# A change to a kernel

A Trainium2 kernel in Tile. Each change is traced through the code before it is run; then its result is given, and at the end why.

## The inputs

From the reference program:

~~~python
kernel_name = 'mk_macaron_d4_jaxref_r8_46a4c3'
~~~

The reference program's inputs, by name, type and shape:

~~~text
L0_attn_x: float32 [2, 1024, 128]
L0_attn_log_A: float32 [128]
L0_attn_B_w: float32 [128, 128]
L0_attn_B_b: float32 [128]
L0_attn_C_w: float32 [128, 128]
L0_attn_C_b: float32 [128]
L0_ffn_cn_w1: float32 [128, 128]
L0_ffn_cn_b1: float32 [128]
L0_ffn_cn_w2: float32 [128, 64]
L0_ffn_cn_b2: float32 [64]
L0_ffn_cn_w3: float32 [64, 32]
L0_ffn_cn_b3: float32 [32]
L0_ffn_cn_w4: float32 [32, 1]
L0_ffn_cn_b4: float32 [1]
L0_ffn_gc_w1: float32 [128, 64]
L0_ffn_gc_b1: float32 [64]
L0_ffn_gc_w2: float32 [64, 32]
L0_ffn_gc_b2: float32 [32]
L0_ffn_gc_w3: float32 [32, 1]
L0_ffn_gc_b3: float32 [1]
L0_ffn_adaptive_range: float32 [1]
L1_attn_Wq: float32 [128, 128]
L1_attn_bq: float32 [128]
L1_attn_Wk: float32 [128, 128]
L1_attn_bk: float32 [128]
L1_attn_Wv: float32 [128, 128]
L1_attn_bv: float32 [128]
L1_attn_Wo: float32 [128, 128]
L1_attn_bo: float32 [128]
L1_ffn_router_w: float32 [128, 8]
L1_ffn_up_w: float32 [7, 128, 512]
L1_ffn_gate_w: float32 [7, 128, 512]
L1_ffn_down_w: float32 [7, 512, 128]
L1_ffn_shared_up_w: float32 [128, 512]
L1_ffn_shared_gate_w: float32 [128, 512]
L1_ffn_shared_down_w: float32 [512, 128]
L2_attn_norm_w: float32 [128]
L2_attn_norm_b: float32 [128]
L2_attn_qkv_w: float32 [384, 128]
L2_attn_qkv_b: float32 [384]
L2_attn_proj_w: float32 [128, 128]
L2_attn_proj_b: float32 [128]
L2_ffn_w1_w: float32 [512, 128]
L2_ffn_w1_s: float32 [512]
L2_ffn_w2_w: float32 [512, 128]
L2_ffn_w2_s: float32 [512]
L2_ffn_h1_w: float32 [512, 512]
L2_ffn_h1_s: float32 [512]
L2_ffn_h2_w: float32 [512, 512]
L2_ffn_h2_s: float32 [512]
L2_ffn_w3_w: float32 [128, 512]
L2_ffn_w3_s: float32 [128]
L3_attn_norm1_w: float32 [128]
L3_attn_norm2_w: float32 [128]
L3_attn_g_wq: float32 [128, 128]
L3_attn_g_kv_down: float32 [128, 32]
L3_attn_g_k_up: float32 [32, 32]
L3_attn_g_v_up: float32 [32, 32]
L3_attn_g_wo: float32 [128, 128]
L3_attn_l_wq: float32 [128, 128]
L3_attn_l_wk: float32 [128, 32]
L3_attn_l_wv: float32 [128, 32]
L3_attn_l_wo: float32 [128, 128]
L3_ffn_Wg: float32 [128, 32]
L3_ffn_W1: float32 [32, 128, 64]
L3_ffn_W2: float32 [32, 64, 128]
L3_ffn_W3: float32 [32, 128, 64]
L3_ffn_Ws1: float32 [128, 128]
L3_ffn_Ws2: float32 [128, 128]
L3_ffn_Ws3: float32 [128, 128]
~~~

## The kernel

This version passes the check below. Parts that the changes do not touch are left out, as marked.

~~~python
from contextlib import ExitStack
import numpy as np
import concourse.bass as bass
import concourse.tile as tile
from concourse import bass_utils, mybir
from concourse.bass import ds, ts
F32 = mybir.dt.float32
F32R = mybir.dt.float32r
BF16 = mybir.dt.bfloat16
I32 = mybir.dt.int32
AF = mybir.ActivationFunctionType
ALU = mybir.AluOpType
# ... lines 13 to 15 left out
T = 2048
NT = 16
D = 128
CH = 4
LN_EPS = 1e-5
NB = 22
# ... lines 22 to 27 stand in the diff
    def add(self, name, a):
        a = np.asarray(a)
        if a.ndim == 1:
            a = a[:, None]
        self.at[name] = (self.n, a.shape[0], a.shape[1])
        self.parts.append(a)
        self.n += a.shape[1]
    def array(self):
        out = np.zeros((128, self.n), np.float32)
        for (o, r, c), a in zip(self.at.values(), self.parts):
            out[:r, o : o + c] = a
        return out
def rep(v, rows=128):
    return np.ascontiguousarray(np.broadcast_to(np.asarray(v).reshape(1, -1), (rows, np.asarray(v).size)))
def host_layout(i):
# ... lines 43 to 74 left out
    packs["pa"] = a
# ... lines 76 to 105 left out
    e.add("nb", f["L2_attn_norm_b"])
    e.add("wqk", f["L2_attn_qkv_w"][:256].T)
    e.add("bqk", rep(f["L2_attn_qkv_b"][:256]))
# ... lines 109 to 133 left out
    n.add("go", f["L3_attn_g_wo"])
    n.add("lqkv", np.concatenate([f["L3_attn_l_wq"][:, hq], f["L3_attn_l_wk"][:, hk], f["L3_attn_l_wv"]], axis=1))
    n.add("lo", f["L3_attn_l_wo"])
    for key, base in (("grope", 1000000.0), ("lrope", 10000.0)):
# ... lines 138 to 141 left out
        n.add(key, cs.reshape(8, 128, 16).transpose(1, 0, 2).reshape(128, 128))
# ... lines 143 to 147 left out
    def hid(w):
# ... lines 149 to 153 left out
    extra = {"ident": np.eye(128, dtype=np.float32), "l1up": cols(up), "l1gate": cols(gate), "l1down": hid(down)}
    extra["l2w"] = np.concatenate(
        [f["L2_ffn_w1_w"].T, f["L2_ffn_w2_w"].T]
        + [hid(np.ascontiguousarray(f[f"L2_ffn_{n}_w"].T)) for n in ("h1", "h2", "w3")],
        axis=1,
    )
    def pairs(w):
        return w.reshape(16, 2, 128, 64).transpose(2, 0, 3, 1).reshape(128, 2048)
    w1, w3 = pairs(f["L3_ffn_W1"]), pairs(f["L3_ffn_W3"])
    w2 = f["L3_ffn_W2"].reshape(16, 2, 64, 128).transpose(2, 1, 0, 3).reshape(128, 2048)
    parts = [w[:, 512 * g : 512 * g + 512] for g in range(4) for w in (w1, w3, w2)]
    extra["l3w"] = np.concatenate(parts + [f["L3_ffn_Ws1"], f["L3_ffn_Ws3"], f["L3_ffn_Ws2"]], axis=1)
    arrays = {n: p.array() for n, p in packs.items()}
# ... lines 167 to 172 stand in the diff
        self.const = self.pool("const", 1)
        self.st = self.pool("st", 4)
        self.lnp = self.pool("lnp", 1)
        self.uid = 0
        self.pool_copy = False
        self.side = self.l1cx = self.l2cx = self.l3cx = self.nacx = self.hl = self.akcx = None
        self.work, self.rest = "left", "right"
    def mark(self, label):
        pass
    def tp(self, name, bufs, **k):
        if k.get("space") is not DRAM:
# ... lines 184 to 187 left out
    def psum(self, shape=(128, 512), dt=F32, tag="ps", bufs=None):
        self.uid += 1
        bufs = self.ps_bufs if bufs is None else bufs
        return self.ps.tile(list(shape), dt, name=f"{tag}_{self.uid}", tag=tag, bufs=bufs)
    def t(self, pool, tag, shape, dt=F32, bufs=None):
        self.uid += 1
        k = {} if bufs is None else {"bufs": bufs}
        return pool.tile(list(shape), dt, name=f"{tag}_{self.uid}", tag=tag, **k)
    def load_pack(self, pool, name, engines=None):
# ... lines 197 to 199 left out
        def get(key):
            o, r, c = self.at[name][key]
            return tl[:r, o : o + c]
        return get
    def setup(self):
        nc = self.nc
        self.X = self.const.tile([128, NT, D], F32, name="X")
        xv = self.ins["x"].rearrange("(t p) d -> p t d", p=128)
        for c in range(CH):
            nc.scalar.dma_start(self.X[:, 4 * c : 4 * c + 4, :], xv[:, 4 * c : 4 * c + 4, :])
        self.ident = self.const.tile([128, 128], F32, name="ident")
        nc.sync.dma_start(self.ident, self.ins["ident"])
    def finish(self):
        ov = self.out.rearrange("(t p) d -> p t d", p=128)
        for c in range(CH):
            self.nc.sync.dma_start(ov[:, 4 * c : 4 * c + 4, :], self.X[:, 4 * c : 4 * c + 4, :])
    def rsqrt_steps(self, v, n, eps, mul=1.0):
        V = self.nc.vector
# ... lines 218 to 240 left out
    def all(self, steps):
        while True:
            try:
                next(steps)
# ... lines 245 to 248 left out
    def ln_steps(self, x, n, out):
        V = self.nc.vector
        st = self.t(self.st, "ln_st", [128, n, 6])
        mv = self.t(self.st, "ln_mv", [128, n, 2])
        for i in range(n):
            yield "V", 202, 0
            V.bn_stats(st[:, i, :], x[:, i, :])
        for i in range(n):
            yield "V", 75, 0
            V.bn_aggr(mv[:, i, :], st[:, i, :])
        r = yield from self.rsqrt_steps(mv[:, :, 1], n, LN_EPS)
        for i in range(n):
            yield "V", 256, 0
            V.tensor_scalar(out[:, i, :], x[:, i, :], mv[:, i, 0:1], r[:, i : i + 1], ALU.subtract, ALU.mult)
    def ln_tok(self, *a):
        self.all(self.ln_steps(*a))
    def timed(self, *streams, spare=()):
        free, now = {}, 0
        live = [[0, next(s, self), s, 0] for s in streams] + [[0, ("P", 0), s, 0] for s in spare]
        while True:
# ... lines 269 to 274 left out
            live = [r for r in live if r[1] is not self]
            if all(r[2] in spare for r in live):
                return
            at, _, i = min((max(r[0], free.get(r[1][0], 0)), r[3], i) for i, r in enumerate(live) if r[1] is not None)
            r = live[i]
            eng, took = r[1][:2]
# ... lines 281 to 290 left out
    def ln_T(self, c):
        y = self.t(self.lnp, "ln_y", [128, 4, D])
        self.ln_tok(self.X[:, 4 * c : 4 * c + 4, :], 4, y)
        return self.transposes(y, 4)
    def l0_prep(self, c):
        nc = self.nc
        A = self.A = self.load_pack(c, "pa")
# ... lines 298 to 305 left out
        sg = c.tile([128, 1], F32, name="l0_sg")
# ... lines 307 to 313 left out
    def l0_turned(self, P, b, k, engine="A", sums=None):
        c = 2 * b + k
        ln = self.t(P, f"ln{c}", [128, 4, D])
# ... lines 317 to 321 left out
        self.nc.scalar.activation(y, p, AF.Copy, accum_out=sums)
        return y
    def l0_ffn(self, P, b, k, sh):
        nc, A = self.nc, self.A
        mm = nc.tensor.matmul
        V, S = nc.vector, nc.scalar
# ... lines 328 to 335 left out
        for cyc in range(3):
            sw = tile("S", [128, 512])
# ... lines 338 to 345 left out
            if cyc == 0 and k == 1:
# ... lines 347 to 354 left out
                g1 = self.t(self.st, "l0_g1", [64, 1])
# ... lines 356 to 396 left out
            base = tile("ln", [128, 4, D]).rearrange("p t d -> p (t d)")
# ... lines 398 to 406 left out
        xs = self.X[:, 4 * c : 4 * c + 4, :].rearrange("p n f -> p (n f)")
        yield "V", 600
        V.scalar_tensor_tensor(xs, p, 0.5, xs, ALU.mult, ALU.add)
    def l0_attn(self, P, b, k, sh):
        nc, A = self.nc, self.A
        mm = nc.tensor.matmul
        c = 2 * b + k
        y = yield from self.l0_turned(P, b, k)
        xs = self.X[:, 4 * c : 4 * c + 4, :]
# ... lines 416 to 432 left out
        xs = xs.rearrange("p n f -> p (n f)")
        yield "V", 600
        nc.vector.tensor_tensor(xs, xs, q, ALU.add)
    def l0(self):
# ... lines 437 to 441 left out
        with self.tp("l0w", 1) as W, self.tp("l0", 1) as P:
# ... lines 443 to 452 left out
            def loads():
                for _ in pre:
                    yield "D", 5000
            E = mybir.EngineType
            with self.tc.manual_schedule(engines={E.PE, E.Activation, E.DVE}):
                self.timed(loads(), *(chunk(b, k) for b in range(2) for k in range(2)))
    def tick(self):
        if self.side is not None and next(self.side, self) is self:
            self.side = None
    def rush(self):
        while self.side is not None:
            self.tick()
# ... lines 465 to 468 left out
    def split(self, hi, lo, src, hi_eng, lo_eng):
        if hi_eng is self.nc.scalar:
            hi_eng.copy(hi, src)
        else:
            hi_eng.tensor_copy(hi, src)
        lo_eng.tensor_tensor(lo, src, hi.bitcast(F32), ALU.subtract)
    def mm3(self, out, wh, wl, xh, xl, start=True, stop=True):
        mm = self.nc.tensor.matmul
        mm(out, wh, xh, start=start, stop=False)
        mm(out, wh, xl, start=False, stop=False)
        mm(out, wl, xh, start=False, stop=stop)
# ... lines 480 to 482 left out
        P = self.l1cx.enter_context(self.tp("l1w", 1, side=side))
# ... lines 484 to 509 left out
        P = self.l1cx.enter_context(self.tp("l1w2", 1, side=side))
# ... lines 511 to 521 left out
    def l1_heads(self, side, keep=2):
        P = self.l1hP = self.l1cx.enter_context(self.tp("l1h", 1, side=side))
        self.lgs = P.tile([128, NT, 8], F32, name="lgs")
        self.hl, self.l1keep = {}, keep
    def l1_head(self, c, tiles=None):
        nc, P = self.nc, self.l1hP
        y, yt = tiles or (self.t(P, "y", [128, 4, D], bufs=1), self.t(P, "yt", [128, 512], bufs=1))
# ... lines 529 to 534 left out
        Q = P if c < self.l1keep else self.l1aP
        yh = Q.tile([128, 512], F32R, name=f"yh{c}")
        yl = Q.tile([128, 512], F32R, name=f"yl{c}")
# ... lines 538 to 547 left out
        self.hl[c] = yh, yl
    def l1_ffn(self, then=None):
        nc = self.nc
        mm = nc.tensor.matmul
        V = nc.vector
# ... lines 553 to 561 left out
        with ExitStack() as cx:
# ... lines 563 to 613 left out
                nb = P1.tile([128, 8], F32, name="nb")
                yield "V", 200
                V.tensor_reduce(nb, cmp, AX.X, ALU.add)
                end = P1.tile([128, 8], F32, name="end")
# ... lines 618 to 688 left out
                src = P1.tile([128, NB], I32, name="src")
# ... lines 690 to 697 left out
                be = P1.tile([1, NB, 7], F32, name="be")
# ... lines 699 to 783 left out
            def turn(j, r, h):
                hp = self.transposes(h, 4)
                ht = self.t(P, "ht", [128, 512])
                nc.scalar.copy(ht, hp)
                return j, r, ht
# ... lines 789 to 807 left out
            def loads():
                for _ in ups:
                    yield "D", 3000
            heads = [self.l1_head(c) for c in range(CH) if c not in hl]
            self.timed(loads(), *heads, route(), spare=(every,))
            got, hid, ready = [fetch(0), fetch(1)], [], []
# ... lines 814 to 850 left out
        P = self.akcx.enter_context(self.tp("ak", 1, side="right"))
# ... lines 852 to 856 left out
    def l1_attn(self):
        nc = self.nc
        mm = nc.tensor.matmul
        V, S = nc.vector, nc.scalar
        S1, S2, AV, PT, LAG = 3, 3, 1, 9, 116
        self.pool_copy = False
        with ExitStack() as cx:
# ... lines 864 to 879 left out
            sg = P1.tile([128, 8, 2, 4, 32], F32, name="stg")
# ... lines 881 to 887 left out
            def qkv(b):
                qk = self.t(P, "qk", [128, 8, 256])
                qks[b] = qk
                vp = vps[b]
                for c in range(2):
                    yp = self.ln_T(2 * b + c)
# ... lines 894 to 922 left out
            def prep(u, parts=1):
                b, g = u // 4, u % 4
                kp = kpads[u % 2]
                src = qks[b].rearrange("p t (w h d) -> p t w h d", w=2, d=8)[:, :, :, 4 * g : 4 * g + 4, :]
# ... lines 927 to 979 left out
            def pass2(u):
# ... lines 981 to 984 left out
                for a in range(2):
                    av = self.psum(tag="av", bufs=AV)
                    end = 512 * a + 512
# ... lines 988 to 1035 left out
            first = (n for u in range(8) for n in pass1(u))
# ... lines 1037 to 1039 left out
            ahead, last, done = (v for it in (q0, p0) for v in it), 0, 0
            while at2 < 8 * 144:
                if at1 < 8 * 144 and at1 - at2 < (30 if at2 < 40 else LAG):
                    u, at = at1 // 144, at1 % 144
                    if at1 == 40 or (at == 0 and u):
                        self.weave(ahead)
                        ahead, last, done = (prep(u + 1) if u < 7 else iter(())), at1, 0
# ... lines 1047 to 1050 left out
                    elif at1 - last >= (10 if done < 6 else 6) and (done < 6 or at > LAG + 8):
                        last = at1
# ... lines 1053 to 1071 left out
        V = self.nc.vector
# ... lines 1073 to 1084 left out
    def proj_tok(self, P, o, t0, w, bias=None, X=None):
# ... lines 1086 to 1088 left out
        nc.scalar.copy(oT, p)
        xs = (self.X if X is None else X)[:, t0 : t0 + 4, :]
        if bias is not None:
            nc.gpsimd.tensor_tensor(xs, xs, bias.unsqueeze(1).to_broadcast([128, 4, 128]), ALU.add)
# ... lines 1093 to 1095 left out
        xf = xs.rearrange("p n f -> p (n f)")
        nc.vector.tensor_tensor(xf, xf, q, ALU.add)
    def feat_out(self, P, yT, c, X=None):
        p = self.transposes(yT.rearrange("p (n f) -> p n f", f=128), 4)
        xs = (self.X if X is None else X)[:, 4 * c : 4 * c + 4, :].rearrange("p n f -> p (n f)")
        self.nc.vector.tensor_tensor(xs, xs, p, ALU.add)
    def l2_first(self, side):
        nc = self.nc
        self.l2cx = ExitStack()
        P = self.l2cx.enter_context(self.tp("l2w", 1, side=side))
        self.H = self.load_pack(P, "ph")
        self.E = self.load_pack(P, "pe")
        s3 = P.tile([128, 1], F32, name="l2s3")
        nc.gpsimd.tensor_scalar(s3, self.H("w3s"), 0.5, None, ALU.mult)
        self.l2s3 = s3
        self.w2 = P.tile([128, 5632], F32R, name="l2W")
        self.ne2 = P.tile([128, 11], F32, name="l2ne")
        self.lossy = P.tile([1, 1], I32, name="l2lossy")
        def steps():
            for i in range(11):
# ... lines 1116 to 1118 left out
                nc.scalar.copy(h, t)
                nc.vector.tensor_tensor(t, t, h.bitcast(F32), ALU.not_equal)
                nc.vector.tensor_reduce(self.ne2[:, i : i + 1], t, AX.X, ALU.max)
                yield
            m = P.tile([128, 1], F32, name="l2m")
            nc.vector.tensor_reduce(m, self.ne2, AX.X, ALU.max)
            p = self.psum()
            nc.tensor.transpose(p[0:1, 0:128], m, self.ident)
            n = P.tile([1, 1], F32, name="l2n")
            nc.vector.tensor_reduce(n, p[0:1, 0:128], AX.X, ALU.max)
            nc.vector.tensor_copy(self.lossy, n)
            yield
        return steps()
    def l2(self):
# ... lines 1133 to 1138 left out
        lossy = nc.values_load(
            self.lossy[0:1, 0:1], min_val=0, max_val=1, skip_runtime_bounds_check_because="the maximum of zeros and ones"
        )
        with self.tc.If(lossy == 0) as cmp:
# ... lines 1143 to 1147 left out
    def l2_arm(self, lossy):
        nc = self.nc
        V, S = nc.vector, nc.scalar
        H = self.H
        with ExitStack() as cx:
            WH, WL = self.w2, None
            if lossy:
                PW = cx.enter_context(self.tp("l2w2", 1, side="right"))
                WL = PW.tile([128, 5632], F32R, name="l2WL")
                for o in range(0, 5632, 512):
                    w = slice(o, o + 512)
                    t = self.t(PW, "t", [128, 512], bufs=2)
                    nc.sync.dma_start(t, self.ins["l2w"][:, w])
# ... lines 1161 to 1251 stand in the diff
        mm = nc.tensor.matmul
        def ps():
            return self.psum(tag="pa", bufs=2)
        hT = self.t(P, "hT", [128, 1024], bufs=1)
        sp = self.psum(tag="sp", bufs=1)
        for c in range(2):
# ... lines 1258 to 1317 stand in the diff
        P = self.l3P = self.l3cx.enter_context(self.tp("l3w", 1, side=side))
        self.M = self.load_pack(P, "pm")
        ltf = P.tile([128, 128], F32, name="ltf")
        nc.gpsimd.memset(ltf, 1.0)
        nc.gpsimd.affine_select(
# ... lines 1323 to 1331 left out
        self.gD = [dp.tile([32, 512], F32, name=f"gates{c}") for c in range(CH)]
        self.routed, self.w3 = {}, {}
# ... lines 1334 to 1337 left out
    def l3_steps(self, P, g):
        nc = self.nc
        H, L, n = self.w3[g]
        for o in range(0, 3 * n, 512):
            w = min(512, 3 * n - o)
            t = self.t(P, "ld", [128, 512], bufs=3)
            nc.sync.dma_start(t[:, :w], self.ins["l3w"][:, 1536 * g + o : 1536 * g + o + w])
            lo = nc.vector if o // 512 % 2 else nc.gpsimd
            self.split(H[:, o : o + w], L[:, o : o + w], t[:, :w], nc.scalar, lo)
            yield
    def l3_room(self, c):
        self.routed[c] = [self.t(self.l3P, f"y{x}", [128, 512], F32R, bufs=2) for x in "hl"]
    def l3_route(self, c, ps, P=None):
        nc, M, P = self.nc, self.M, P or self.l3P
        V, S = nc.vector, nc.scalar
# ... lines 1353 to 1367 stand in the diff
        l3 = lg[:, 0:128].rearrange("p (t e) -> p t e", e=32)
        def sm(tag, shape=(128, 4, 32), dt=F32):
            return self.t(P, tag, list(shape), dt, bufs=1)
# ... lines 1371 to 1420 stand in the diff
    def l3_ffn(self, then=iter(())):
        nc = self.nc
        V, S = nc.vector, nc.scalar
        mm = nc.tensor.matmul
        if not self.l3cx:
            self.l3_first("left")
            self.weave(self.l3_steps(self.l3P, 0))
        with ExitStack() as cx:
            PW = cx.enter_context(self.tp("l3w2", 1, side="left"))
            P = cx.enter_context(self.tp("l3b", 2, side="right"))
            for g in range(1, 5):
                self.l3_room3(PW, g)
            self.side = (v for g in range(1, 5) for v in self.l3_steps(PW, g))
            def weights(e, k):
                H, L, n = self.w3[e // 4]
                w = slice(n * k + 128 * (e % 4), n * k + 128 * (e % 4) + 128)
                return H[:, w], L[:, w]
            acc = {}
            gates = {}
            def gate(n):
                c, e = divmod(n, 17)
                if c < CH and e < 16:
# ... lines 1443 to 1445 left out
            def hidden(c, e):
                yh, yl = self.routed[c]
                h1 = self.psum(tag="h13", bufs=4)
                self.mm3(h1, *weights(e, 0), yh, yl)
                h3 = self.psum(tag="h13", bufs=4)
                self.mm3(h3, *weights(e, 1), yh, yl)
                sg = self.t(P, "sg", [128, 512], bufs=3)
                S.activation(sg, h1, AF.Silu)
                h = self.t(P, "h", [128, 512], bufs=3)
                if e < 16:
                    V.tensor_tensor(sg, sg, gates.pop(17 * c + e), ALU.mult)
                V.tensor_tensor(h, sg, h3, ALU.mult)
                hh = self.t(P, "hh", [128, 512], F32R, bufs=3)
                hl = self.t(P, "hl", [128, 512], F32R, bufs=3)
                self.split(hh, hl, h, S, nc.gpsimd)
                return c, e, hh, hl
            def result(c, e, hh, hl):
                if e == 0:
                    acc[c] = self.psum(tag="acc", bufs=1)
                self.mm3(acc[c], *weights(e, 2), hh, hl, start=(e == 0), stop=(e == 16))
                if e == 16:
                    yT = self.t(P, "yT", [128, 512], bufs=1)
                    S.activation(yT, acc[c], AF.Copy, scale=0.5)
# ... lines 1469 to 1475 stand in the diff
                gate(n)
            lag = []
            for c in range(CH):
                ahead = route(c + 1) if c + 1 < CH and c + 1 not in self.routed else iter(())
                for e in range(17):
                    lag.append(hidden(c, e))
                    gate(17 * c + e + GATES - 1)
                    if len(lag) > 2:
                        result(*lag.pop(0))
                    if e > 2:
                        next(ahead, None)
                    if e % 3 and 17 * c + e > 20:
                        next(then, None)
                    self.tick()
                for _ in ahead:
# ... lines 1491 to 1493 left out
            for _ in then:
# ... lines 1495 to 1497 left out
    def l3_attn_first(self, side):
        nc = self.nc
        V = nc.vector
        self.nacx = ExitStack()
        P = self.naP = self.nacx.enter_context(self.tp("na0", 1, side=side))
        N = self.N = self.load_pack(P, "pn")
        self.sg = P.tile([128, 4, 5, 4, 32], F32, name="sg")
        nc.gpsimd.memset(self.sg, 0.0)
        self.nb = [self.l3_batch(P, 0)]
# ... lines 1507 to 1514 left out
    def l3_batch(self, P, b):
        nc = self.nc
        R = P.tile([128, 8, D], F32, name=f"R{b}")
# ... lines 1518 to 1523 left out
    def l3_heads(self, n, b):
        nc, N, P, sg = self.nc, self.N, self.naP, self.sg
        V, S = nc.vector, nc.scalar
        mm = nc.tensor.matmul
        rope = N("lrope" if n else "grope").rearrange("p (t w d) -> p t w d", t=8, w=2)
        R, kp, vp, qs = self.nb[b]
        def tile(tag, shape):
            return self.t(P, tag, shape, bufs=1)
        for c in range(2):
            r4 = R[:, 4 * c : 4 * c + 4, :]
            if n == 0:
                self.ln_tok(self.X[:, 8 * b + 4 * c : 8 * b + 4 * c + 4, :], 4, r4)
# ... lines 1536 to 1546 left out
            a = tile("a", [128, 4, D])
            V.tensor_tensor(a, r4, rs.unsqueeze(2).to_broadcast([128, 4, D]), ALU.mult)
            yield
            yp = self.transposes(a, 4)
            y = tile("y", [128, 512])
            S.copy(y, yp)
            qk = tile("qk", [128, 4, 160])
            yield
            for i in range(4):
# ... lines 1556 to 1558 left out
                S.copy(vp[:, ti, 0:36].rearrange("p (h d) -> p h d", d=9)[:, :, 0:8], p[:, 160:192].rearrange("p (h d) -> p h d", d=8))
# ... lines 1560 to 1600 left out
    def l3_attn(self):
        nc = self.nc
        V, S = nc.vector, nc.scalar
        mm = nc.tensor.matmul
# ... lines 1605 to 1608 left out
        N = self.N
        with ExitStack() as cx:
# ... lines 1611 to 1626 left out
            def out(n, b, g, av, a):
                ot = ots[n, b]
                self.attn_half(P, av, ot[:, 4 * a : 4 * a + 4], g, V if n == 0 else S)
                if g == 3:
                    R = self.nb[b][0]
                    self.proj_tok(P, ot[:, 4 * a : 4 * a + 4, :], 4 * a, N("lo" if n else "go"), X=R)
                    if n:
                        t0 = 8 * b + 4 * a
                        xs = self.X[:, t0 : t0 + 4, :]
# ... lines 1636 to 1639 left out
            def whole(b, g):
                if g == 0:
                    ots[0, b] = self.t(P, "ot", [128, 8, 128])
                _, kp, _, qs = self.nb[b]
                for a in range(2):
                    av = self.psum(tag="av", bufs=AV)
                    end = 512 * a + 512
                    for kc in range(4 * a + 3, -1, -1):
                        n = min(end - 128 * kc, 512)
                        w = max(n, 256)
                        pts = []
                        for j in range(4):
                            p = self.psum(tag="s2", bufs=S2)
                            mm(p[:, 0:w], kp[:, g, 128 * kc : 128 * kc + 128], qs[:, j, end - w : end], start=True, stop=True)
                            pt = self.t(P, "pt", [128, 512], bufs=10)
                            S.activation(pt[:, 0:n], p[:, w - n : w], AF.Exp, scale=sc)
# ... lines 1656 to 1665 left out
                            pts.append(pt)
# ... lines 1667 to 1669 left out
                        owed.append(
# ... lines 1671 to 1674 left out
                    owed.append(lambda av=av, a=a: out(0, b, g, av, a))
            def near(b, g):
                if g == 0:
                    ots[1, b] = self.t(P, "ot", [128, 8, 128])
                _, kp, _, qs = self.nb[b]
                avs = {}
                for kc in range(7, -1, -1):
# ... lines 1682 to 1687 left out
                    for jj in range(2):
# ... lines 1689 to 1698 left out
                        S.activation(half, p.rearrange("p (w q) -> p w q", w=2)[:, :, o : o + n], AF.Exp, scale=sc)
# ... lines 1700 to 1706 left out
                    for a in (1, 0):
                        lo, hi = max(q0, 512 * a), min(512 * a + 512, q0 + n)
                        if lo < hi:
                            owed.append(
# ... lines 1711 to 1714 left out
                        if kc == 3 * a:
                            owed.append(lambda av=avs[a], a=a: out(1, b, g, av, a))
            def beside(main, it, every):
                for k, _ in enumerate(main):
                    if k % every == every - 1:
                        next(it, None)
                    self.tick()
                for _ in it:
                    pass
            S2, AV, KEEP = 4, 2, 2
            beside((v for g in range(4) for v in whole(0, g)), self.l3_heads(0, 1), 7)
            settle()
            beside((v for g in range(4) for v in whole(1, g)), self.l3_heads(1, 0), 7)
            settle()
            beside((v for g in range(4) for v in near(0, g)), self.l3_heads(1, 1), 2)
# ... lines 1730 to 1736 stand in the diff
        self.nacx.close()
        self.nacx = None
STAGES = ["l0", "l1_ffn", "l1_attn", "l1_ffn2", "l2", "l3_ffn1", "l3_attn", "l3_ffn"]
def build(tc, ins, out, at, stages=None):
    with ExitStack() as ctx:
        net = Net(tc, ctx, ins, out, at)
        net.setup()
        for s in STAGES if stages is None else stages:
            with net.tp("ps", 1, space=PSUM) as net.ps:
                net.ps_bufs = {"l1_attn": 1, "l2": 5, "l3_ffn": 3, "l3_ffn1": 3, "l3_attn": 2}.get(s, 8)
# ... lines 1747 to 1751 left out
def kernel(**inputs):
    import concourse.bacc as bacc
    from concourse.bass_utils import run_bass_kernel_spmd
    arrays, at = host_layout(inputs)
# ... lines 1756 to 1761 left out
    out = nc.dram_tensor("out_0_dram", (T, D), F32, kind="ExternalOutput").ap()
    with tile.TileContext(nc) as tc:
        build(tc, ins, out, at)
    r = run_bass_kernel_spmd(nc, [feeds], core_ids=[0])
    return r.results[0]["out_0_dram"].reshape(np.asarray(inputs["L0_attn_x"]).shape)
~~~

## The check

Each version is built for the chip and then run in the instruction-level simulator with its race detector on. The run must end, and the outputs must be finite and agree with the reference within bounds. A version can fail by a data race, a semaphore race, a deadlock, NaN or inf, wrong values, a read of memory that it has not written, or a refusal by the build. The simulator fills memory that was never written with NaN and refuses most reads of bytes that still belong to an earlier tile. Tile gives a tile its slot at its first write; tiles of one tag take their slots in the order in which the code first writes them, while other ready work may be reordered; a deadlock over slots is found when the kernel is built.

## Change 1, to the kernel above

~~~diff
--- before.py
+++ after.py
@@ -22,6 +22,7 @@
 LATENCY = 127
 START = 7700, 7700, 11700, 13700
 GATES = 4
+PAIRS = 14
 class Pack:
     def __init__(self):
         self.at, self.parts, self.n = {}, [], 0
@@ -167,6 +168,76 @@
     arrays.update(extra)
     arrays["x"] = f["L0_attn_x"].reshape(T, D)
     return arrays, {n: p.at for n, p in packs.items()}
+class Step:
+    def __init__(self, prio, after, eng=None, ns=0, fn=None, gen=None, take=(), give=()):
+        self.prio, self.after = prio, [a for a in after if a is not None]
+        self.eng, self.ns, self.fn, self.gen, self.take, self.give = eng, ns, fn, gen, take, give
+        self.at = self.end = None
+class Plan:
+    def __init__(self):
+        self.steps, self.prio = [], 0
+    def ring(self, size):
+        return {"size": size, "taken": []}
+    def buffer(self, ring):
+        return {"ring": ring, "readers": 0, "free": None}
+    def add(self, eng, ns, fn, after=(), take=(), give=(), prio=None):
+        for g in give:
+            g["readers"] += 1
+        self.steps.append(Step(self.prio if prio is None else prio, after, eng, ns, fn, None, take, give))
+        return self.steps[-1]
+    def chain(self, gen, after=(), prio=None):
+        self.steps.append(Step(self.prio if prio is None else prio, after, gen=gen))
+        return self.steps[-1]
+    def ready(self, s):
+        if s.at is None:
+            if any(a.end is None for a in s.after):
+                return None
+            s.at = max((a.end + LATENCY for a in s.after), default=0)
+            if s.gen:
+                self.go(s)
+        t = s.at
+        for g in s.take:
+            size, taken = g["ring"]["size"], g["ring"]["taken"]
+            if len(taken) >= size:
+                old = taken[len(taken) - size]["free"]
+                if old is None:
+                    return None
+                t = max(t, old)
+        return t
+    def go(self, s):
+        for n in s.gen:
+            if n is not None:
+                s.eng, s.ns = n[:2]
+                return
+        s.end = s.at
+    def run(self):
+        free = {}
+        while self.steps:
+            best = None
+            for s in self.steps:
+                t = self.ready(s)
+                if t is not None:
+                    key = max(t, free.get(s.eng, 0)), s.prio
+                    if best is None or key < best[0]:
+                        best = key, s
+            assert best is not None, "no step can be taken"
+            (t, _), s = best
+            if s.end is None:
+                end = free[s.eng] = t + s.ns
+                for g in s.take:
+                    g["ring"]["taken"].append(g)
+                if s.gen:
+                    s.at = end + LATENCY
+                    self.go(s)
+                else:
+                    s.fn()
+                    s.end = end
+                for g in s.give:
+                    g["readers"] -= 1
+                    if not g["readers"]:
+                        g["free"] = end
+            if s.end is not None:
+                self.steps.remove(s)
 class Net:
     def __init__(self, tc, ctx, ins, out, at):
         self.tc, self.nc, self.ctx, self.ins, self.out, self.at = tc, tc.nc, ctx, ins, out, at
@@ -1161,91 +1232,143 @@
                     nc.gpsimd.tensor_tensor(WL[:, w], t, WH[:, w].bitcast(F32), ALU.subtract)
             P = cx.enter_context(self.tp("l2b", 2 - lossy, side="left"))
             PA = cx.enter_context(self.tp("l2c", 2 - lossy, side="left"))
-            self.side = self.l3_steps(self.l3P, 0)
-            def hl(src):
-                h = self.t(P, "hh", [128, 512], F32R, bufs=10 - lossy)
-                l = self.t(P, "hl", [128, 512], F32R, bufs=10 - lossy)
-                self.split(h, l, src, V, V)
-                return h, l
-            def part(o, xs, off, stride, ks, n):
-                mm = nc.tensor.matmul
-                for k in ks:
-                    w = slice(off + k * stride, off + k * stride + 128)
-                    xh, xl = xs[k]
-                    mm(o, WH[:, w], xh, start=(k == 0), stop=False)
+            plan = Plan()
+            banks = plan.ring(self.ps_bufs)
+            pairs, fs, sgs = plan.ring(PAIRS - 5 * lossy), plan.ring(3), plan.ring(3)
+            mm = nc.tensor.matmul
+            def bank():
+                return plan.buffer(banks)
+            def take(g):
+                g["tile"] = self.psum()
+                return g["tile"]
+            def pair():
+                return plan.buffer(pairs)
+            def take_pair(g):
+                h, l = (self.t(P, f"h{x}", [128, 512], F32R, bufs=PAIRS - 5 * lossy) for x in "hl")
+                g["tile"] = h, l
+                return h
+            part_ns = 640 if lossy else 427
+            def part(g, x, w, first, last, after, **k):
+                def fn():
+                    o = take(g) if first else g["tile"]
+                    xh, xl = x["tile"]
+                    mm(o, WH[:, w], xh, start=first, stop=False)
                     if lossy:
                         mm(o, WL[:, w], xh, start=False, stop=False)
-                    mm(o, WH[:, w], xl, start=False, stop=(k == n - 1))
-            hid = {}
-            def first(m):
-                yp = self.ln_T(m % CH)
-                y = self.t(P, "y", [128, 512])
-                S.copy(y, yp)
-                xs = [hl(y)]
-                hid[m] = []
+                    mm(o, WH[:, w], xl, start=False, stop=last)
+                return plan.add("P", part_ns, fn, after, take=[g] if first else [], give=[x], **k)
+            def cut(x, f, src, after, give):
+                def fn():
+                    h, l = x["tile"]
+                    V.tensor_tensor(l, src(), h.bitcast(F32), ALU.subtract)
+                return plan.add("V", 600, fn, after, give=give)
+            turned = [None]
+            def col(w):
+                return slice(w, w + 128)
+            def first(m, after):
+                c, ln = m % CH, [None]
+                def norm():
+                    ln[0] = self.t(self.lnp, "ln_y", [128, 4, D])
+                    yield from self.ln_steps(self.X[:, 4 * c : 4 * c + 4, :], 4, ln[0])
+                n = plan.chain(norm(), [after, turned[-1]])
+                g, x = bank(), pair()
+                def turn():
+                    p = take(g)
+                    for i in range(4):
+                        nc.tensor.transpose(p[:, 128 * i : 128 * i + 128], ln[0][:, i, :], self.ident)
+                n = plan.add("P", 430, turn, [n], take=[g])
+                turned.append(n)
+                n = plan.add("A", 570, lambda: S.copy(take_pair(x), g["tile"]), [n], take=[x])
+                n = cut(x, None, lambda: g["tile"], [n], [g])
+                out = []
                 for o in range(4):
-                    g = self.psum()
-                    part(g, xs, 128 * o, 0, (0,), 1)
-                    u = self.psum()
-                    part(u, xs, 512 + 128 * o, 0, (0,), 1)
-                    sg = self.t(P, "sg", [128, 512])
-                    S.activation(sg, g, AF.Silu, scale=H("w1s")[:, o : o + 1])
-                    f = self.t(P, "f", [128, 512], bufs=3)
-                    V.scalar_tensor_tensor(f, u, H("w2s")[:, o : o + 1], sg, ALU.mult, ALU.mult)
-                    hid[m].append(hl(f))
-                    yield
-            def middle(m, nm, off):
-                hs, ns = hid[m], []
-                def end(g, o):
-                    f = self.t(P, "f", [128, 512], bufs=3)
-                    S.activation(f, g, AF.Gelu, scale=H(nm)[:, o : o + 1])
-                    ns.append(hl(f))
-                g0, g1 = self.psum(), self.psum()
-                for o, g in enumerate((g0, g1)):
-                    part(g, hs, off + 128 * o, 512, range(3), 4)
-                    yield
-                for o, g in enumerate((g0, g1)):
-                    part(g, hs, off + 128 * o, 512, (3,), 4)
-                    end(g, o)
-                for o in (2, 3):
-                    g = self.psum()
-                    part(g, hs, off + 128 * o, 512, range(4), 4)
-                    end(g, o)
-                    yield
-                hid[m] = ns
-            def last(m):
-                g = self.psum()
-                part(g, hid[m], 5120, 128, range(4), 4)
-                yo = self.t(P, "yo", [128, 512])
-                S.activation(yo, g, AF.Copy, scale=self.l2s3)
-                yield
-                self.feat_out(P, yo, m % CH)
-                yield
-            def ffns():
-                yield from first(0)
-                for m in range(2 * CH):
-                    yield from middle(m, "h1s", 1024)
-                    yield from middle(m, "h2s", 3072)
-                    if m + 1 < 2 * CH:
-                        yield from first(m + 1)
-                    yield from last(m)
+                    plan.prio += 1
+                    a, b = bank(), bank()
+                    na = part(a, x, col(128 * o), True, True, [n])
+                    nb = part(b, x, col(512 + 128 * o), True, True, [n])
+                    sg, f, y = plan.buffer(sgs), plan.buffer(fs), pair()
+                    def silu(sg=sg, a=a, o=o):
+                        sg["tile"] = self.t(P, "sg", [128, 512], bufs=3)
+                        S.activation(sg["tile"], a["tile"], AF.Tanh, scale=s1[:, o : o + 1])
+                    def gated(sg=sg, a=a):
+                        V.scalar_tensor_tensor(sg["tile"], sg["tile"], 1.0, a["tile"], ALU.add, ALU.mult)
+                    def product(sg=sg, b=b, f=f, o=o):
+                        f["tile"] = self.t(P, "f", [128, 512], bufs=3)
+                        V.scalar_tensor_tensor(f["tile"], b["tile"], s12[:, o : o + 1], sg["tile"], ALU.mult, ALU.mult)
+                    na = plan.add("A", 570, silu, [na], take=[sg])
+                    na = plan.add("V", 660, gated, [na], give=[a])
+                    na = plan.add("V", 660, product, [na, nb], take=[f], give=[b, sg])
+                    na = plan.add("A", 570, lambda y=y, f=f: S.copy(take_pair(y), f["tile"]), [na], take=[y])
+                    out.append((y, cut(y, f, lambda f=f: f["tile"], [na], [f])))
+                return out
+            def middle(hs, nm, off):
+                out = []
+                for o in range(4):
+                    plan.prio += 1
+                    g, n = bank(), None
+                    for k, (x, after) in enumerate(hs):
+                        n = part(g, x, col(off + 128 * o + 512 * k), k == 0, k == 3, [n, after])
+                    f, y = plan.buffer(fs), pair()
+                    def gelu(y=y, g=g, o=o):
+                        S.activation(take_pair(y), g["tile"], AF.Gelu, scale=H(nm)[:, o : o + 1])
+                    def again(f=f, g=g, o=o):
+                        f["tile"] = self.t(P, "f", [128, 512], bufs=3)
+                        S.activation(f["tile"], g["tile"], AF.Gelu, scale=H(nm)[:, o : o + 1])
+                    a = plan.add("A", 570, gelu, [n], take=[y], give=[g])
+                    a = plan.add("A", 570, again, [n, a], take=[f], give=[g])
+                    out.append((y, cut(y, f, lambda f=f: f["tile"], [a], [f])))
+                return out
+            def last(m, hs):
+                g, q, n = bank(), bank(), None
+                plan.prio += 1
+                for k, (x, after) in enumerate(hs):
+                    n = part(g, x, col(5120 + 128 * k), k == 0, k == 3, [n, after])
+                yo = [None]
+                def scaled():
+                    yo[0] = self.t(P, "yo", [128, 512])
+                    S.activation(yo[0], g["tile"], AF.Copy, scale=self.l2s3)
+                def turn():
+                    p = take(q)
+                    for i in range(4):
+                        nc.tensor.transpose(p[:, 128 * i : 128 * i + 128], yo[0][:, 128 * i : 128 * i + 128], self.ident)
+                def add():
+                    c = m % CH
+                    xs = self.X[:, 4 * c : 4 * c + 4, :].rearrange("p n f -> p (n f)")
+                    V.tensor_tensor(xs, xs, q["tile"], ALU.add)
+                n = plan.add("A", 570, scaled, [n], give=[g])
+                n = plan.add("P", 430, turn, [n], take=[q])
+                return plan.add("V", 600, add, [n], give=[q])
+            s1 = self.t(P, "s1", [128, 4])
+            V.tensor_scalar(s1, H("w1s"), 0.5, None, ALU.mult)
+            s12 = self.t(P, "s12", [128, 4])
+            V.tensor_tensor(s12, s1, H("w2s"), ALU.mult)
             def pa():
                 return self.psum(tag="pa", bufs=2)
-            others = {
-                32: self.l2_attn(PA, 0),
-                60: self.l2_attn(PA, 1),
-                74: self.l3_route(0, pa, PA),
-                90: self.l3_route(1, pa, PA),
-            }
-            live = []
-            for n, _ in enumerate(ffns()):
-                if n in others:
-                    live.append(others[n])
-                while live and next(live[0], self) is self:
-                    live.pop(0)
-                self.tick()
-            assert not live
-            self.rush()
+            def loads():
+                for _ in self.l3_steps(self.l3P, 0):
+                    yield "A", 570
+            plan.chain(loads(), prio=1000)
+            ended, attn, route, hs = {}, {}, None, {}
+            for m in range(2 * CH):
+                for k in (m, m + 1):
+                    if k in hs or k == 2 * CH:
+                        continue
+                    plan.prio = 100 * m + (25 if k > m else 0)
+                    hs[k] = first(k, attn[k // 2 - 2] if k >= CH else None)
+                plan.prio = 100 * m + 20
+                x = middle(hs[m], "h1s", 1024)
+                plan.prio += 10
+                x = middle(x, "h2s", 3072)
+                plan.prio += 10
+                n = last(m, x)
+                if m < CH and m % 2:
+                    attn[m // 2] = plan.chain(self.l2_attn(PA, m // 2), [n, prev, attn.get(0)], prio=100 * m + 250)
+                if CH <= m < CH + 2:
+                    route = plan.chain(self.l3_route(m - CH, pa, PA), [n, route, attn[1]], prio=100 * m + 350)
+                prev = n
+            E = mybir.EngineType
+            with self.tc.manual_schedule(engines={E.PE, E.Activation, E.DVE}):
+                plan.run()
     def l2_attn(self, P, b):
         nc, E = self.nc, self.E
         V, S = nc.vector, nc.scalar
@@ -1258,60 +1381,72 @@
             t0 = 8 * b + 4 * c
             xs = self.X[:, t0 : t0 + 4, :]
             u = self.t(P, "u", [128, 4, D])
-            self.ln_tok(xs, 4, u)
-            yield
+            yield from self.ln_steps(xs, 4, u)
             w = self.t(P, "w", [128, 4, D])
-            self.ln_tok(u, 4, w)
+            yield from self.ln_steps(u, 4, w)
             nc.gpsimd.tensor_tensor(xs, xs, u, ALU.add)
-            yield
+            yield "P", 430
             p = ps()
             for i in range(4):
                 nc.tensor.transpose(p[:, i * 128 : i * 128 + 128], w[:, i, :], self.ident)
+            yield "V", 600
             V.tensor_scalar(hT[:, 512 * c : 512 * c + 512], p, E("nw"), E("nb"), ALU.mult, ALU.add)
-            yield
-            for i in range(4):
-                p = ps()
-                mm(p[:, 0:256], hT[:, 512 * c + 128 * i : 512 * c + 128 * i + 128], E("wqk"), start=True, stop=True)
-                qk = self.t(P, "qk", [128, 256], bufs=3)
-                V.tensor_tensor(qk, p[:, 0:256], E("bqk"), ALU.add)
-                if i % 2:
-                    yield
-                n = 4 * c + i
-                mm(sp[:, 0:128], qk[:, 0:128], qk[:, 128:256], start=(n == 0), stop=(n == 7))
-        yield
+            qk = {}
+            for i in range(5):
+                if i < 4:
+                    yield "P", 427, 0
+                    p = ps()
+                    mm(p[:, 0:256], hT[:, 512 * c + 128 * i : 512 * c + 128 * i + 128], E("wqk"), start=True, stop=True)
+                if i > 0:
+                    yield "P", 214, 0
+                    n = 4 * c + i - 1
+                    mm(sp[:, 0:128], qk[i - 1][:, 0:128], qk[i - 1][:, 128:256], start=(n == 0), stop=(n == 7))
+                if i < 4:
+                    yield "V", 330
+                    qk[i] = self.t(P, "qk", [128, 256], bufs=3)
+                    V.tensor_tensor(qk[i], p[:, 0:256], E("bqk"), ALU.add)
         mx = self.t(self.st, "l2mx", [128, 1])
+        yield "V", 200
         V.tensor_reduce(mx, sp[:, 0:128], AX.X, ALU.max)
         nm = self.t(self.st, "l2nm", [128, 1])
+        yield "V", 75
         V.tensor_scalar(nm, mx, -1.0 / 32, None, ALU.mult)
         ex = self.t(P, "ex", [128, 128])
         sm = self.t(self.st, "l2sm", [128, 1])
+        yield "A", 250
         S.activation(ex, sp[:, 0:128], AF.Exp, bias=nm, scale=1.0 / 32, accum_out=sm)
+        yield "V", 75
         V.reciprocal(sm, sm)
+        yield "V", 200
         V.tensor_scalar(ex, ex, sm, None, ALU.mult)
-        yield
+        yield "P", 214
         p = ps()
         mm(p[:, 0:128], ex, E("wp"), start=True, stop=True)
         G = self.t(P, "G", [128, 128])
+        yield "V", 200
         V.tensor_copy(G, p[:, 0:128])
-        yield
+        yield "P", 214
         p = ps()
         mm(p[:, 0:128], E("wv"), G, start=True, stop=True)
         W = self.t(P, "W", [128, 128])
+        yield "V", 200
         V.tensor_copy(W, p[:, 0:128])
+        yield "P", 214
         p = ps()
         mm(p[:, 0:128], E("bv"), G, start=True, stop=True)
         bb = self.t(P, "bb", [128, 128])
+        yield "V", 200
         V.tensor_tensor(bb, p[:, 0:128], E("bp"), ALU.add)
-        yield
         for c in range(2):
             xs = self.X[:, 8 * b + 4 * c : 8 * b + 4 * c + 4, :]
             nc.gpsimd.tensor_tensor(xs, xs, bb.unsqueeze(1).to_broadcast([128, 4, 128]), ALU.add)
+            yield "P", 860
             q = ps()
             for i in range(4):
                 mm(q[:, 128 * i : 128 * i + 128], hT[:, 512 * c + 128 * i : 512 * c + 128 * i + 128], W, start=True, stop=True)
             xf = xs.rearrange("p n f -> p (n f)")
+            yield "V", 600
             V.tensor_tensor(xf, xf, q, ALU.add)
-            yield
     def l3_first(self, side):
         nc = self.nc
         self.l3cx = ExitStack()
@@ -1353,15 +1488,22 @@
         mm = nc.tensor.matmul
         cnt = self.cnt
         yt = self.t(P, "yt", [128, 4, D], bufs=1)
-        self.ln_tok(self.X[:, 4 * c : 4 * c + 4, :], 4, yt)
-        yield
+        yield from self.ln_steps(self.X[:, 4 * c : 4 * c + 4, :], 4, yt)
+        yield None
+        yield "P", 430
         p = ps()
         for i in range(4):
             nc.tensor.transpose(p[:, i * 128 : i * 128 + 128], yt[:, i, :], self.ident)
+        yield "A", 570
         y = self.t(P, "y", [128, 512], bufs=1)
         S.copy(y, p)
-        self.split(*self.routed[c], y, V, V)
-        yield
+        yield "V", 330
+        yh, yl = self.routed[c]
+        V.tensor_copy(yh, y)
+        yield "V", 600
+        V.tensor_tensor(yl, y, yh.bitcast(F32), ALU.subtract)
+        yield None
+        yield "P", 220
         lg = ps()
         for i in range(4):
             mm(lg[:, 32 * i : 32 * i + 32], y[:, 128 * i : 128 * i + 128], M("wg"), start=True, stop=True)
@@ -1371,50 +1513,70 @@
         def bc(a):
             return a.unsqueeze(2).to_broadcast([128, 4, 32])
         mx = sm("mx", (128, 4))
+        yield "V", 200
         V.tensor_reduce(mx, l3, AX.X, ALU.max)
         pr = sm("pr")
+        yield "V", 200
         V.tensor_tensor(pr, l3, bc(mx), ALU.subtract)
+        yield "A", 250
         S.activation(pr, pr, AF.Exp)
-        yield
+        yield None
         sums = sm("sums", (128, 4))
+        yield "V", 200
         V.tensor_reduce(sums, pr, AX.X, ALU.add)
+        yield "V", 75
         V.reciprocal(sums, sums)
+        yield "V", 200
         V.tensor_tensor(pr, pr, bc(sums), ALU.mult)
         top = sm("top", (128, 4, 8))
+        yield "V", 400
         for i in range(4):
             V.max(top[:, i, :], pr[:, i, :])
-        yield
+        yield None
         gt, eq, inc = sm("gt"), sm("eq"), sm("inc")
         v4 = top[:, :, 3:4].to_broadcast([128, 4, 32])
+        yield "V", 200
         V.tensor_tensor(gt, pr, v4, ALU.is_gt)
+        yield "V", 200
         V.tensor_tensor(eq, pr, v4, ALU.is_equal)
         cg = sm("cg", (128, 4))
+        yield "V", 200
         V.tensor_reduce(cg, gt, AX.X, ALU.add)
+        yield "V", 330
         V.tensor_tensor_scan(
             inc.rearrange("p t e -> p (t e)"), M("seg"), eq.rearrange("p t e -> p (t e)"), 0.0, ALU.mult, ALU.add
         )
-        yield
+        yield None
+        yield "V", 200
         V.tensor_tensor(inc, inc, bc(cg), ALU.add)
+        yield "V", 200
         V.scalar_tensor_tensor(eq, inc, 4.0, eq, ALU.is_le, ALU.mult)
         mk = sm("mk", dt=BF16)
+        yield "V", 200
         V.tensor_tensor(mk, gt, eq, ALU.add)
+        yield "V", 400
         for i in range(4):
             n = 4 * c + i
             V.tensor_tensor(cnt[:, n + 1, :], cnt[:, n, :], mk[:, i, :], ALU.add)
-        yield
+        yield None
+        yield "P", 110
         rk = ps()
         mm(rk[:, 0:128], self.lt3, mk.rearrange("p t e -> p (t e)"), start=True, stop=False)
         mm(rk[:, 0:128], self.on3, cnt[:, 4 * c : 4 * c + 4, :].rearrange("p t e -> p (t e)"), start=False, stop=True)
+        yield "V", 200
         V.tensor_tensor(pr, pr, mk, ALU.mult)
+        yield "V", 200
         V.scalar_tensor_tensor(pr, rk[:, 0:128].rearrange("p (t e) -> p t e", e=32), 1024.0, pr, ALU.is_lt, ALU.mult)
-        yield
+        yield None
+        yield "P", 430
         wp = ps()
         for i in range(4):
             nc.tensor.transpose(wp[:32, 128 * i : 128 * i + 128], pr[:, i, :], self.ident)
         wT = self.t(P, "wT", [32, 512], bufs=1)
+        yield "V", 330
         V.tensor_copy(wT, wp[:32, :])
         nc.sync.dma_start(self.gD[c], wT)
-        yield
+        yield None
     def l3_ffn1(self):
         self.l3_attn_first("right")
         self.l3_ffn(self.l3_heads(0, 0))
@@ -1469,7 +1631,7 @@
                     self.feat_out(P, yT, c)
             def route(c):
                 self.l3_room(c)
-                return self.l3_route(c, self.psum)
+                return (v for v in self.l3_route(c, self.psum) if v is None)
             if 0 not in self.routed:
                 self.weave(route(0))
             for n in range(GATES - 1):
@@ -1730,7 +1892,7 @@
             settle()
             for c in range(2):
                 self.l3_room(c)
-            routes = (v for c in range(2) for v in self.l3_route(c, self.psum))
+            routes = (v for c in range(2) for v in self.l3_route(c, self.psum) if v is None)
             beside((v for g in range(4) for v in near(1, g)), routes, 3)
             settle()
             self.rush()
~~~

### Trace

1. The diff, hunk by hunk.
   - `PAIRS = 14` is a new constant.
   - `Step` and `Plan` simulate engine times and emit each step's instructions in simulated order; rings count slots.
   - `l2_arm` drops `hl`, `part`, `first`, `middle`, `last`, `ffns` and rebuilds them as plan steps. Tags are `hh`/`hl` (14 or 9), `sg` and `f` (3), `yo`, `s1`, `s12`, and PSUM tag `ps` (5). Silu becomes Tanh plus arithmetic, and the run sits in `manual_schedule`.
   - `l2_attn` gets timed yields and a reordered qk loop, on tags `pa` (2) and `sp` (1).
   - `l3_route` gets timed yields and `None` yields, with its split written out.
   - The two other callers of `l3_route` filter for `None`.

2. How does `Plan` treat a generator? `ready` calls `go` once the predecessors have ended, which runs code up to the first tuple yield. When the step is picked, `go` runs the next piece. In `l2_attn` the piece before the first tuple only makes tiles. In `l3_steps` it issues the first load and split, which depend on nothing in the arm. An exhausted generator gets `s.end = s.at` and is then removed. No operation is skipped or issued before its predecessors.

3. Is the Silu replacement exact? `s1 = 0.5*w1s`. `silu` writes tanh(s1·a), `gated` makes (tanh+1)·a, and `product` makes b·s12·that with `s12 = s1*w2s`. The result is w1s·a·0.5·(1+tanh(w1s·a/2))·w2s·b, which is silu(w1s·a)·w2s·b. Both `scalar_tensor_tensor` calls take one PSUM tensor and one SBUF tensor, within the one-PSUM-input limit of the Trainium skill's PSUM page. `s1` and `s12` are written on DVE before `plan.run()`.

4. Column offsets. The new `first` uses `col(128 * o)` and `col(512 + 128 * o)`, the middles use `off + 128 * o + 512 * k`, and last uses `5120 + 128 * k`. The old values are 128·o, 512+128·o, off+128·o+k·512 and 5120+k·128. For o=3, k=3, off=3072 both give 4992. Accumulation flags are `k == 0` and `k == 3`, and the parts of one group are chained through `n`. Each group has its own bank, so one group's start cannot clear another's bits.

5. High and low parts. In `middle`, `gelu` writes the F32R high tile and `again` writes the same function of the same bank to `f`; `cut` subtracts. The high tile is written by ACT before `cut`, which follows `[a]`, and the low tile is written by `cut`. Parts wait for `after`, the cut step, so both halves exist. In `first`, the copy and the cut read the same transposed bank. Bank `g` in `first` is given only by `cut`, but the copy comes before it. Loop variables are bound as defaults (`y=y, g=g, o=o`). The unbound `g` and `x` in `first` are never reassigned there.

6. Can a slot be asked for before its release is emitted? A take needs `taken[len(taken) - size]["free"]` set, and that happens only after the last reader's `fn` has run. With 14 pairs, the fifteenth take needs pair 0 free, so every real slot wait points at earlier emitted code. `hl` tiles are first written in cut order, which can differ from `hh` order, but at most 14 pairs are live and a slot comes from the free pool. `sg`, `f` and `ps` use matching ring sizes 3, 3 and 5. Banks are 5 + 2 (`pa`) + 1 (`sp`) = 8.

7. Can the plan itself stop at "no step can be taken"? A middle needs 4 inputs and 4 outputs. The next `first` adds one x and four results: 13 of 14. With 9 pairs in the lossy arm, x0,a..d,x1,e,f,g fill the ring; h reuses x0. The next output needs `a` free, which needs the o=3 group's first part. Groups o=0..3 can stand in four of five banks without any gelu, so `a` can be released. A later `first` may seize a pair or bank in an idle gap. It is ranked by priority only on ties, so this is not excluded by hand. The printed lines show neither a certain block nor a proof against one; it stays a residual risk.

8. Tiles without rings. `ln_y` has one user at a time, because `norm` follows `[after, turned[-1]]` and the turn is the last reader. `yo` is read by a transpose 127 ns after the scaling, while the next `last` lies a whole chunk later in data dependence. At one buffer a reversal would need the turn to starve for that long, and its priority is the lower number. The `st` pool has 4 slots against at most three norm chains at once: one `first`, one attention and one route.

9. Dependences through X.
   - At m=1 the attention waits for `n` (last 1) and `prev` (last 0). At m=3 it waits for last 3, last 2 and `attn[0]`.
   - `first(4)` is added at m=3 with `attn[0]`, `first(5)` at m=4 with `attn[0]`, and `first(6)` at m=5 and `first(7)` at m=6 with `attn[1]`, present since m=3.
   - The routes at m=4 and 5 wait for that chunk's last, the former route and `attn[1]`. This also keeps the `PA` and `pa` tiles with one chain at a time.
   - GpSimd updates of X inside the attention sit between the DVE steps as before, and Tile adds the semaphores.

10. The qk loop. At i=0 it runs a matmul to `p`, then the DVE add to `qk[0]`. At i=2 it runs `p` for 2, then the `sp` matmul n=4c+1 from `qk[1]`, then `qk[2]`. At i=4 only n=4c+3 runs. For c=1, n ends at 7 with stop. Each `qk[i-1]` is written one trip before its read. Three buffers cover two live tiles, and `p` never needs more than two banks.

11. `l3_route` has 8 `None` yields: after the norm, split, exp, top, scan, count, rank and final DMA. The old version had 8 plain yields at those places, so `next(ahead, None)` and `beside(..., 3)` advance the same amounts. The split is `tensor_copy` and then a subtract on DVE, as `split` with `V, V` gave.

12. Space. The non-lossy arm gains 4 pairs (16 KiB) and one `sg` (2 KiB), and loses two `y` (4 KiB): +14 KiB. The lossy arm held 26 KiB more in `l2w2` and now gains about 2 KiB. Old per-partition sums, with PA doubling of u, w, ex, G, W, bb worth about 6 KiB, are about 64 against 74. The new ones are about 78 against 76, so the peak grows about 4 KiB over one that fits. The full total cannot be formed.

13. Weighing. Arithmetic, offsets, slot releases and X ordering close. The riskiest new access is the part's read of the low tile, closed by `part(..., [n, after])` with `after` the cut. The remaining doubts are ring exhaustion in the greedy plan and about 4 KiB of space, neither shown to fail. The forecast is a pass, with a build-time stop as the main alternative.

Verdict before the run: it passes the check (chance of passing: 75 in 100).

### Result

The version passed the check.

## Why change 1 passed

A near version deadlocked:

~~~text
DeadlockException: Deadlock detected!
Tile hT_2900_10317 (needed by I-10438, InstTensorScalarPtr from kernel.py::1393) is waiting for a slot of tag 'hT' of pool 'l2c' (bufs=1); all of that tag's slots are held by hT_2788_9923.
If the tiles on a line above must be live at the same time, raise bufs= for their tag or give some of them another tag.
  line 1925, in kernel: with tile.TileContext(nc) as tc:
~~~

From that version to this one:

~~~diff
--- before.py
+++ after.py
@@ -1363,5 +1363,5 @@
                 n = last(m, x)
                 if m < CH and m % 2:
-                    attn[m // 2] = plan.chain(self.l2_attn(PA, m // 2), [n, prev], prio=100 * m + 250)
+                    attn[m // 2] = plan.chain(self.l2_attn(PA, m // 2), [n, prev, attn.get(0)], prio=100 * m + 250)
                 if CH <= m < CH + 2:
                     route = plan.chain(self.l3_route(m - CH, pa, PA), [n, route, attn[1]], prio=100 * m + 350)
~~~

The rule, from the code and Tile's slot rule: `Plan` counts slots only for tiles in its rings. The `l2_attn` tiles are in no ring, so only the step graph keeps two attention chains apart. The sharpest case is `hT`, taken with `bufs=1`: both halves are written early by `V.tensor_scalar(hT[...], p, ...)` and read last by the closing matmuls against `W`.

In the near version the second chain waited for `[n, prev]`, that is `last(3)` and `last(2)`. Chunks 0 to 3 have `after` None in `first`, so neither depends on `attn[0]`. Nothing then stopped the second chain from entering while the first was unfinished.

Its message names an `InstTensorScalarPtr` whose `hT_2900_10317` waits for the slot held by `hT_2788_9923`. Likely this is the second chain's `hT` write, emitted on DVE ahead of steps that the first chain still needs. `manual_schedule` for PE, Activation and DVE likely fixes the emitted order.

The passing line adds `attn.get(0)`: None at m=1, filtered out by `Step`, and the first chain at m=3. The routes follow `attn[1]` and the former route, so `PA`, `pa` and `sp` serve one chain at a time.

On a chip. No chip run of this version is shown, and a pass in the simulator leaves that open.

The trace in hindsight. Step 9 decided it: at m=3 the chain waits for "last 3, last 2 and `attn[0]`", which keeps one chain on `PA` and `pa`. Step 6's "every real slot wait" holds only for ring tiles; `hT` has no ring.

Step 8 has two false claims. "at most three norm chains at once" should be two: every route waits for `attn[1]`, so attention and route never overlap. The next `last` is not later "in data dependence": no step of chunk m+1's FFN needs `last(m)` when m+1 is below 4. Only simulated time and priority separate the two `yo` uses there.

The build settles step 7's ring doubt and step 12's space doubt.

To carry over. When hand-planned emission lets coroutine chains overlap, check each single-buffer tile that no ring counts, and find the dependency that makes the second chain wait for the first to finish.
